# A change to a kernel

A Trainium2 kernel in raw Bass. Each change is traced through the code before it is run; then its result is given, and at the end why.

## The inputs

The reference program's inputs, by name, type and shape:

~~~text
x: float32 [50000, 128]
src: int32 [12500]
dst: int32 [12500]
edge_type_4: int32 [12500]
L0_gnn_W1_0: float32 [128, 128]
L0_gnn_W1_1: float32 [128, 128]
L0_gnn_b1: float32 [128]
L0_gnn_W2_0: float32 [128, 128]
L0_gnn_W2_1: float32 [128, 128]
L0_gnn_b2: float32 [128]
L1_gnn_W_msg: float32 [128, 128]
L1_gnn_b_msg: float32 [128]
L1_gnn_w_ih: float32 [384, 128]
L1_gnn_w_hh: float32 [384, 128]
L1_gnn_b_ih: float32 [384]
L1_gnn_b_hh: float32 [384]
L1_gnn_ln_gamma: float32 [128]
L1_gnn_ln_beta: float32 [128]
L2_gnn_W_rel: float32 [4, 128, 128]
L2_gnn_film_rel: float32 [4, 128, 256]
L2_gnn_h_bias: float32 [128]
L2_gnn_loop_w: float32 [128, 128]
L3_gnn_W_neigh: float32 [128, 128]
L3_gnn_b_neigh: float32 [128]
L3_gnn_W_self: float32 [128, 128]
L3_gnn_b_self: float32 [128]
~~~

## The kernel

This version passes the check below. Parts that the changes do not touch are left out, as marked.

~~~python
from contextlib import ExitStack
from functools import partial
import concourse.bass as bass
from concourse import mybir
F32 = mybir.dt.float32
F16 = mybir.dt.float16
BF16 = mybir.dt.bfloat16
I32 = mybir.dt.int32
ALU = mybir.AluOpType
ACT = mybir.ActivationFunctionType
P = 128
TPB = 4
BLK = P * TPB
# ... lines 14 to 16 left out
def cdiv(a, b):
    return -(-a // b)
def pipeline(eng, count, steps, depth):
    most = max(lag for lag, _ in steps)
    def position(i):
        for lag, fn in steps:
            b = i - lag
            if 0 <= b < count:
                fn(b, b % depth, b // depth)
    peeled = (1 + cdiv(max(most, 1), depth)) * depth
    end = (count - 1) // depth * depth
    if end <= peeled:
        for i in range(count + most):
            position(i)
        return
    for i in range(peeled):
        position(i)
    with eng.Fori(peeled // depth, end // depth) as n:
        for k in range(depth):
            for lag, fn in steps:
                fn(n * depth + (k - lag), (k - lag) % depth, n + (k - lag) // depth)
    for i in range(end, count + most):
        position(i)
def reused(b, slots):
    return not isinstance(b, int) or b >= slots
class Bench:
# ... lines 43 to 51 left out
    def sb(self, name, shape, dt=F32):
        return self.ctx.enter_context(self.nc.sbuf_tensor(f"{self.name}_{name}", shape, dt))
    def ps(self, name, shape=(P, BLK), dt=F32):
        return self.ctx.enter_context(self.nc.psum_tensor(f"{self.name}_{name}", list(shape), dt))
    def sem(self, name):
        self.used.append(self.nc.alloc_semaphore(f"{self.name}_{name}"))
        return self.used[-1]
    def sems(self, name, n):
        return [self.sem(f"{name}{i}") for i in range(n)]
    def settle(self, eng):
        eng.sem_inc(self.settled, 1)
# ... lines 63 to 65 left out
def flat(ap):
    return ap.rearrange("p t d -> p (t d)")
def tiles(ap):
    return ap.rearrange("p (t d) -> p t d", t=TPB)
def over_tiles(row):
    return row.unsqueeze(1).to_broadcast([P, TPB, P])
def block_rows(table, b, slots, tail=None):
    rows = table[bass.ds(b * BLK, BLK), :] if tail is None else table[bass.ds(b * BLK, tail * TPB), :]
    return rows.rearrange("(t p) d -> p t d", t=TPB) if slots else rows.rearrange("(p t) d -> p t d", t=TPB)
# ... lines 75 to 77 left out
        self.sums = w.sb(f"{name}_sums", [P, depth, TPB, 3])
# ... lines 79 to 113 left out
    def apply(self, nc, act, out, x, b, u, function=ACT.Relu):
# ... lines 115 to 119 left out
class Fetch:
    def __init__(self, w, name, depth, table, column, limit):
        self.index = w.sb(f"{name}_index", [P, depth, TPB], I32)
        self.copied = w.sem(f"{name}_copied")
        self.bench = w
        self.done = w.sems(f"{name}_done", depth)
        self.table, self.column, self.limit = table, column, limit
    def issue(self, nc, pool, out, b, u, r, half=None):
        if half != 1:
            self.name_rows(nc, pool, b, u, r)
        for t in halves(half):
            nc.gpsimd.indirect_dma_start(
                out=out[:, t], out_offset=None, in_=self.table,
                in_offset=bass.IndirectOffsetOnAxis(ap=self.index[:, u, t:t + 1], axis=0),
                bounds_check=self.limit - 1, oob_is_err=False).then_inc(self.done[u], 16)
    def name_rows(self, nc, pool, b, u, r):
        w = self.bench
        if reused(b, self.index.shape[1]):
            pool.wait_ge(self.done[u], 64 * r)
            w.settle(pool)
        nc.gpsimd.tensor_copy(self.index[:, u], self.column[:, bass.ds(b * TPB, TPB)]).then_inc(self.copied, 1)
        pool.wait_ge(self.copied, b + 1)
        w.settle(pool)
    def arrived(self, eng, u, r):
        eng.wait_ge(self.done[u], 64 * (r + 1))
def row_stage(nc, name, c, blocks, slots, source, out, *, gather=None, mend=None, keep=None, norm=True, extra=None,
              sums=None, update=None, message=None, message_scale=None, message_out=None,
              bias=None, relu=False, tail_in=None, tail_out=None, scatter=None):
    D = 6 if slots else 8
    with Bench(nc, name) as w:
# ... lines 150 to 152 left out
        hT = w.sb("hT", [P, D, BLK])
        y = w.sb("y", [P, D, TPB, P])
        msg = w.sb("msg", [P, D, TPB, P]) if message is not None else None
        window = w.sb("window", [P, D, TPB + 2, P]) if sums is not None else None
        same = w.sb("same", [P, D, TPB, 3, P]) if sums is not None else None
        p_t = [w.ps(f"p_t{i}") for i in range(2)]
        p_y = [w.ps(f"p_y{i}") for i in range(2)]
        p_m = [w.ps(f"p_m{i}") for i in range(2)]
        ln = Norm(w, "ln", D) if norm else None
        fetch = None
# ... lines 163 to 167 left out
        loaded = w.sems("loaded", D)
# ... lines 169 to 171 left out
        multiplied = w.sem("multiplied")
        y_ready = w.sem("y_ready")
        msg_ready = w.sem("msg_ready")
        y_stored = w.sems("y_stored", D)
# ... lines 176 to 200 left out
        ahead = 2 if fetch is not None else 0
# ... lines 202 to 257 left out
            def bring(b, u, r):
                if gather is not None:
                    slot_free(pool, b, u, r)
                else:
                    pool.wait_ge(loaded[u], 16 * loads * (r + 1))
                fetch.issue(nc, pool, x[:, u], b, u, r)
# ... lines 264 to 298 left out
        def _(dve):
            def statistics(b, u, r):
                input_ready(dve, u, r)
                ln.statistics(nc, dve, x[:, u], b, u)
            def finish(b, u, r):
# ... lines 304 to 319 left out
        def _(pe):
            def turn(b, u, r):
# ... lines 322 to 330 left out
            def multiply(b, u, r):
# ... lines 332 to 339 left out
                for t in range(TPB):
                    left = hT[:, u, t * P:(t + 1) * P]
                    if update is not None:
                        to = p_y[u % 2][:, t * P:(t + 1) * P]
# ... lines 344 to 353 left out
        def _(act):
            def lift(b, u, r):
# ... lines 356 to 368 left out
            def apply(b, u, r):
                input_ready(act, u, r)
                ln.apply(nc, act, hn[:, u], x[:, u], b, u).then_inc(norm_ready, 1)
            steps = []
# ... lines 373 to 378 left out
def mean_stage(nc, name, c, blocks, slots, source, weight, total):
    D = 4
    with Bench(nc, name) as w:
# ... lines 382 to 386 left out
        loaded = w.sems("loaded", D)
        h_ready = w.sem("h_ready")
        w_ready = w.sem("w_ready")
        multiplied = w.sem("multiplied")
        blk = w.block()
        @blk.sync
        def _(sp):
            def load(b, u, r):
# ... lines 395 to 400 left out
        def _(pool):
            def inverse(b, u, r):
# ... lines 403 to 405 left out
        def _(dve):
            def statistics(b, u, r):
# ... lines 408 to 415 left out
        def _(act):
            def rectify(b, u, r):
# ... lines 418 to 424 left out
        def _(pe):
            def add(b, u, r):
                pe.wait_ge(h_ready, b + 1)
                pe.wait_ge(w_ready, b + 1)
                for t in range(TPB):
                    first = isinstance(b, int) and b == 0 and t == 0
                    end = isinstance(b, int) and b == blocks - 1 and t == TPB - 1
                    last = nc.tensor.matmul(acc[:, 0:1], h[:, u, t], wt[:, u, t:t + 1], start=first, stop=end)
                last.then_inc(multiplied, 1)
            pipeline(nc.tensor, blocks, [(1, add)], D)
def gru_stage(nc, name, c, blocks, slots, source, out, *, mend=None, sums=None, message=None, message_out=None):
    D, H = 8, 4
    with Bench(nc, name) as w:
# ... lines 438 to 440 left out
        hT = w.sb("hT", [P, H, BLK])
# ... lines 442 to 445 left out
        sT = w.sb("sT", [P, 2, BLK]) if sums is not None or message is not None else None
# ... lines 447 to 449 left out
        yg = w.sb("yg", [P, 2, TPB, P])
        y = w.sb("y", [P, 2, TPB, P])
        if message is not None:
            msg = w.sb("msg", [P, H, TPB, P])
            p_m = w.ps("p_m")
# ... lines 455 to 462 stand in the diff
            p_q = w.ps("p_q")
            p_i = w.ps("p_i")
        G = 2 if message is None and sums is None else 1
        p_t, p_n = w.ps("p_t"), w.ps("p_n")
        p_r, p_z, p_y = ([w.ps(f"{n}{i}") for i in range(G)] for n in ("p_r", "p_z", "p_y"))
        ln, ln2 = Norm(w, "ln", D), Norm(w, "ln2", D)
        fetch = Fetch(w, "mend", D, mend[0], mend[1], mend[0].shape[0]) if mend is not None else None
        loads = 1
        loaded = w.sems("loaded", D)
        loaded_sums = w.sems("loaded_sums", H)
# ... lines 473 to 475 left out
        s = {n: w.sem(n) for n in names}
        stored = w.sems("stored", 2)
        msg_stored = w.sems("msg_stored", H)
        blk = w.block()
        ahead = 1 if fetch is not None else 0
        pool_helps = fetch is None
        more = 1 if pool_helps else 0
# ... lines 483 to 490 left out
        def _(sp):
            def load(b, u, r):
# ... lines 493 to 507 left out
            def store(b, u, r):
# ... lines 509 to 515 left out
            steps = [(0, load)]
# ... lines 517 to 530 left out
        def _(pool):
            def bring(b, u, r):
                pool.wait_ge(loaded[u], 16 * (r + 1))
                fetch.issue(nc, pool, x[:, u], b, u, r)
            def power(b, u, r):
# ... lines 536 to 541 left out
            def power2(b, u, r):
                ln2.power(nc, pool, c.minus_half, b, u)
            def shifts2(b, u, r):
                ln2.shifts(nc, pool, b, u)
            def shifts(b, u, r):
# ... lines 547 to 550 left out
            steps = [(0, bring)] if fetch is not None else []
# ... lines 552 to 557 left out
        def _(dve):
            def statistics(b, u, r):
                input_ready(dve, u, r)
                ln.statistics(nc, dve, x[:, u], b, u)
            def step(b, u, r):
# ... lines 563 to 566 left out
                nc.vector.scalar_tensor_tensor(uT[:, v], p_n[:, :], c.b_hn, rT[:, v], ALU.add, ALU.mult).then_inc(s["u_ready"], 1)
                if sums is not None:
                    dve.wait_ge(s["u_ready"], b + 1)
                    nc.vector.tensor_tensor(vT[:, v], p_i[:, :], uT[:, v], ALU.add).then_inc(s["v_ready"], 1)
            def blend(b, u, r):
                v, k = u % 2, u % H
                dve.wait_ge(s["n_ready"], b + 1)
                if not pool_helps:
                    nc.vector.tensor_tensor(dT[:, v], hT[:, k], nT[:, u % H], ALU.subtract).then_inc(s["d_ready"], 1)
# ... lines 576 to 579 left out
                if not add_turned:
                    dve.wait_ge(s["e_ready"], b + 1)
                    nc.vector.tensor_tensor(sT[:, v], eT[:, v], nT[:, k], ALU.add).then_inc(s["s_ready"], 1)
            def send(b, u, r):
# ... lines 584 to 589 left out
                nc.vector.tensor_tensor(msg[:, u % H], tiles(p_m[:, :]), over_tiles(c.b_msg), ALU.add).then_inc(s["msg_ready"], 1)
            def statistics2(b, u, r):
                dve.wait_ge(s["back"], b + 1)
                ln2.statistics(nc, dve, tiles(p_y[u % G][:, :]), b, u)
            def finish(b, u, r):
                v = u % 2
                dve.wait_ge(s["yn_ready"], b + 1)
                nc.vector.tensor_tensor(yg[:, v], yn[:, v], over_tiles(c.gamma), ALU.mult).then_inc(s["yg_ready"], 1)
                dve.wait_ge(s["yg_ready"], b + 1)
# ... lines 599 to 605 stand in the diff
                if reused(b, 2):
                    if isinstance(b, int):
                        dve.wait_ge(stored[v], 16 * (b // 2))
                    else:
                        dve.wait_ge(stored[v], r * (16 * (D // 2)) + 16 * (u // 2))
                nc.vector.tensor_tensor(y[:, v], left[:, v], xb[:, u], ALU.add).then_inc(s["y_ready"], 1)
# ... lines 612 to 618 stand in the diff
            def turn(b, u, r):
                pe.wait_ge(s["norm_ready"], b + 1)
                if reused(b, 1):
                    pe.wait_ge(s["hT_ready"], b)
                for t in range(TPB):
                    last = nc.tensor.transpose(p_t[:, t * P:(t + 1) * P], hn[:, u % H, t], c.ident[:, :])
                last.then_inc(s["turned"], 1)
            def sum_up(b, u, r):
                k = u % H
                if isinstance(b, int):
                    pe.wait_ge(loaded_sums[k], 32 * (b // H + 1))
# ... lines 630 to 643 stand in the diff
                k, v = u % H, u % 2
                pe.wait_ge(s["hT_ready"], b + 1)
                if sums is not None:
                    pe.wait_ge(s["tT_ready"], b + 1)
                if reused(b, G):
                    pe.wait_ge(s["sig"], b - G + 1)
# ... lines 650 to 661 stand in the diff
                    pe.wait_ge(s["msg_ready"], b)
                for t in range(TPB):
# ... lines 664 to 669 stand in the diff
                    pe.wait_ge(s["yn_ready"], b - G + 1)
                for t in range(TPB):
                    to, part = p_y[u % G][:, t * P:(t + 1) * P], slice(t * P, (t + 1) * P)
                    if add_turned:
                        nc.tensor.matmul(to, eT[:, u % 2, part], c.ident[:, :], start=True, stop=False)
                        last = nc.tensor.matmul(to, nT[:, u % H, part], c.ident[:, :], start=False, stop=True)
                    else:
                        last = nc.tensor.transpose(to, sT[:, u % 2, part], c.ident[:, :])
                last.then_inc(s["back"], 1)
            steps = [(ahead + more + 6, back), (ahead + 2, turn)]
# ... lines 680 to 685 stand in the diff
        @blk.scalar
        def _(act):
            def lift(b, u, r):
                act.wait_ge(s["turned"], b + 1)
                if reused(b, H):
                    act.wait_ge(s["d_ready"], b - H + 1)
# ... lines 692 to 703 stand in the diff
                if reused(b, 2):
                    act.wait_ge(s["u_ready"], b - 1)
                nc.scalar.activation(rT[:, v], p_r[u % G][:, :], ACT.Sigmoid, bias=c.b_r)
                if reused(b, H):
                    act.wait_ge(s["e_ready"], b - H + 1)
                nc.scalar.activation(zT[:, u % H], p_z[u % G][:, :], ACT.Sigmoid, bias=c.b_z).then_inc(s["sig"], 1)
            def candidate(b, u, r):
                v = u % 2
                act.wait_ge(s["v_ready" if sums is not None else "u_ready"], b + 1)
                if reused(b, H):
                    act.wait_ge(s["back"], b - H + 1)
                nc.scalar.activation(nT[:, u % H], (vT if sums is not None else uT)[:, v], ACT.Tanh, bias=c.b_n).then_inc(s["n_ready"], 1)
            def scale(b, u, r):
                if reused(b, 2):
                    act.wait_ge(s["yg_ready"], b - 1)
                ln2.apply(nc, act, yn[:, u % 2], tiles(p_y[u % G][:, :]), b, u, ACT.Identity).then_inc(s["yn_ready"], 1)
            def apply(b, u, r):
# ... lines 721 to 723 left out
                ln.apply(nc, act, hn[:, u % H], x[:, u], b, u).then_inc(s["norm_ready"], 1)
            steps = [(ahead + 3, lift)]
            if sums is not None:
# ... lines 727 to 734 stand in the diff
        hT = w.sb("hT", [P, 2, 2, BLK])
        rel = w.sb("rel", [P, D, BLK], I32)
        hm = w.sb("hm", [P, 2, 2, NREL, BLK])
        ms = w.sb("ms", [P, 2, TPB, P])
        gm = w.sb("gm", [P, 2, TPB, P])
# ... lines 740 to 746 stand in the diff
        norm_ready = w.sem("norm_ready")
        turned = w.sem("turned")
        hT_ready = w.sem("hT_ready")
        masked = w.sem("masked")
        multiplied = w.sem("multiplied")
        ms_ready = w.sem("ms_ready")
# ... lines 753 to 765 stand in the diff
                sp.dma_start(rel[:, u], c.relation_row[:, bass.ds(b * BLK, BLK)].to_broadcast([P, BLK])).then_inc(loaded[u], 16)
            def store(b, u, r):
# ... lines 768 to 787 stand in the diff
                for k in range(2):
                    dve.wait_ge(hT_ready, b * 2 + k + 1)
                    if reused(b, 2):
                        dve.wait_ge(multiplied, b * 2 + k - 3)
                    for q in range(NREL):
# ... lines 793 to 798 stand in the diff
                dve.wait_ge(multiplied, b * 2 + 2)
                dve.wait_ge(ms_ready, b + 1)
                nc.vector.tensor_tensor(gm[:, v], f[:, :, 0], ms[:, v], ALU.mult).then_inc(gm_ready, 1)
                dve.wait_ge(gm_ready, b + 1)
# ... lines 803 to 809 stand in the diff
                for k in range(2):
                    pe.wait_ge(norm_ready, b * 2 + k + 1)
                    if reused(b, 1):
                        pe.wait_ge(hT_ready, b * 2 + k - 1)
                    for t in range(TPB):
                        last = nc.tensor.transpose(p_t[k][:, t * P:(t + 1) * P], hn[:, u % 2, k, t], c.ident[:, :])
                    last.then_inc(turned, 1)
# ... lines 817 to 836 stand in the diff
                for k in range(2):
# ... lines 838 to 861 stand in the diff
    with Bench(nc, name) as w:
        x = w.sb("x", [P, D, TPB, P])
        y = w.sb("y", [P, D, TPB, P])
        hn = w.sb("hn", [P, H, TPB, P])
        hT = w.sb("hT", [P, H, BLK])
        aT = w.sb("aT", [P, H, BLK])
        h2 = w.sb("h2", [P, H, TPB, P])
        p_t, p_a, p_y = ([w.ps(f"{n}{i}") for i in range(2)] for n in ("p_t", "p_a", "p_y"))
        acc = w.ps("acc")
# ... lines 871 to 873 left out
        loaded, stored = w.sems("loaded", D), w.sems("stored", D)
        norm_ready, turned, hT_ready, a_done, aT_ready, y_done, y_ready, h2_ready, summed = (
            w.sem(n) for n in ("norm_ready", "turned", "hT_ready", "a_done", "aT_ready", "y_done", "y_ready", "h2_ready",
# ... lines 877 to 879 left out
        def _(sp):
            def load(b, u, r):
                if reused(b, D):
                    sp.wait_ge(y_ready, b - D + 1)
                    w.settle(sp)
                if tail is not None and isinstance(b, int) and b == blocks - 1:
                    sp.dma_start(x[0:tail, u], block_rows(source, b, False, tail)).then_inc(loaded[u], 16)
                else:
                    sp.dma_start(x[:, u], block_rows(source, b, False)).then_inc(loaded[u], 16)
            def store(b, u, r):
                sp.wait_ge(y_ready, b + 1)
                w.settle(sp)
                sp.dma_start(block_rows(out, b, False), y[:, u]).then_inc(stored[u], 16)
            pipeline(nc.sync, blocks, [(0, load), (7, store)], D)
            for u in range(D):
                sp.wait_ge(stored[u], 16 * cdiv(blocks - u, D))
                w.settle(sp)
        @blk.gpsimd
        def _(pool):
            def power(b, u, r):
                ln.power(nc, pool, c.minus_half, b, u)
            def power2(b, u, r):
                ln2.power(nc, pool, c.minus_half, b, u)
            def shifts(b, u, r):
                ln.shifts(nc, pool, b, u)
            def shifts2(b, u, r):
                ln2.shifts(nc, pool, b, u)
            def beside(b, u, r, in_turn):
                every = 2
                e = b // every if isinstance(b, int) else r * (D // every) + u // every
# ... lines 910 to 916 stand in the diff
                        if e * 2 + half >= blocks:
                            side.block(nc, pool, e, e % side.D, e // side.D, half, in_turn)
# ... lines 919 to 928 left out
        def _(dve):
            def lift(b, u, r):
# ... lines 931 to 933 left out
                nc.vector.tensor_copy(hT[:, u % H], p_t[u % 2][:, :]).then_inc(hT_ready, 1)
            def finish(b, u, r):
# ... lines 936 to 939 left out
                nc.vector.scalar_tensor_tensor(flat(y[:, u]), p_y[u % 2][:, :], 0.0, flat(x[:, u]), ALU.max,
                                               ALU.add).then_inc(y_ready, 1)
            def statistics(b, u, r):
                dve.wait_ge(loaded[u], 16 * (r + 1))
                ln.statistics(nc, dve, x[:, u], b, u)
            def statistics2(b, u, r):
                dve.wait_ge(y_ready, b + 1)
# ... lines 947 to 949 left out
        def _(act):
            def rectify(b, u, r):
# ... lines 952 to 954 left out
                nc.scalar.activation(aT[:, u % H], p_a[u % 2][:, :], ACT.Relu, bias=c.b1_col[:, :]).then_inc(aT_ready, 1)
            def apply2(b, u, r):
                if reused(b, H):
                    act.wait_ge(summed, b - H + 1)
                ln2.apply(nc, act, h2[:, u % H], y[:, u], b, u).then_inc(h2_ready, 1)
            def apply(b, u, r):
                act.wait_ge(loaded[u], 16 * (r + 1))
# ... lines 962 to 968 stand in the diff
        def _(pe):
            def sum_up(b, u, r):
# ... lines 971 to 976 left out
            def turn(b, u, r):
# ... lines 978 to 983 left out
            def second(b, u, r):
                pe.wait_ge(aT_ready, b + 1)
                if reused(b, 2):
                    pe.wait_ge(y_ready, b - 1)
                for t in range(TPB):
                    to = p_y[u % 2][:, t * P:(t + 1) * P]
# ... lines 990 to 992 left out
            def first(b, u, r):
# ... lines 994 to 996 left out
                nc.tensor.matmul(p_a[u % 2][:, :], c.weights["W1_0"][:, :], hT[:, u % H], start=True, stop=True).then_inc(a_done, 1)
            pipeline(nc.tensor, blocks, [(7, sum_up), (2, turn), (4, second), (3, first)], D)
def last_nodes_stage(nc, name, c, blocks, source, out, layers, tail):
    D, H = 8, 4
    with Bench(nc, name) as w:
        xs = [w.sb(f"x{k}", [P, D, TPB, P]) for k in range(3)]
        hn = [w.sb(f"hn{k}", [P, H, TPB, P]) for k in range(2)]
        hT = [w.sb(f"hT{k}", [P, H, BLK]) for k in range(2)]
# ... lines 1005 to 1007 left out
        loaded, stored = w.sems("loaded", D), w.sems("stored", D)
        norm_ready, turned, hT_ready, multiplied, x_ready = (
            w.sems(n, 2) for n in ("norm_ready", "turned", "hT_ready", "multiplied", "x_ready"))
# ... lines 1011 to 1017 left out
        def _(sp):
            def load(b, u, r):
# ... lines 1020 to 1022 left out
                sp.dma_start(xs[0][:, u], block_rows(source, b, False)).then_inc(loaded[u], 16)
            def store(b, u, r):
                sp.wait_ge(x_ready[1], b + 1)
                w.settle(sp)
                if tail is not None and isinstance(b, int) and b == blocks - 1:
                    sp.dma_start(block_rows(out, b, False, tail), xs[2][0:tail, u]).then_inc(stored[u], 16)
                else:
                    sp.dma_start(block_rows(out, b, False), xs[2][:, u]).then_inc(stored[u], 16)
            pipeline(nc.sync, blocks, [(0, load), (10, store)], D)
            for u in range(D):
                sp.wait_ge(stored[u], 16 * cdiv(blocks - u, D))
                w.settle(sp)
        @blk.gpsimd
        def _(pool):
            def power(k, b, u, r):
# ... lines 1038 to 1044 stand in the diff
            def add(k, b, u, r):
                dve.wait_ge(multiplied[k], b + 1)
                if reused(b, D):
                    if k == 0:
                        dve.wait_ge(x_ready[1], b - D + 1)
                    else:
                        dve.wait_ge(stored[u], 16 * r)
                nc.vector.tensor_tensor(flat(xs[k + 1][:, u]), p_y[k][u % 2][:, :], flat(xs[k][:, u]), ALU.add).then_inc(x_ready[k], 1)
            def statistics(k, b, u, r):
                input_ready(dve, k, b, u, r)
                lns[k].statistics(nc, dve, xs[k][:, u], b, u)
            pipeline(nc.vector, blocks, [(4, partial(add, 0)), (8, partial(add, 1)), (0, partial(statistics, 0)),
                                         (4, partial(statistics, 1))], D)
        @blk.scalar
        def _(act):
            def lift(k, b, u, r):
                act.wait_ge(turned[k], b + 1)
                if reused(b, H):
                    act.wait_ge(multiplied[k], b - H + 1)
                nc.scalar.activation(hT[k][:, u % H], p_t[k][u % 2][:, :], ACT.Copy).then_inc(hT_ready[k], 1)
            def apply(k, b, u, r):
                input_ready(act, k, b, u, r)
# ... lines 1067 to 1074 stand in the diff
                pe.wait_ge(norm_ready[k], b + 1)
                if reused(b, 2):
                    pe.wait_ge(hT_ready[k], b - 1)
                for t in range(TPB):
                    last = nc.tensor.transpose(p_t[k][u % 2][:, t * P:(t + 1) * P], hn[k][:, u % H, t], c.ident[:, :])
                last.then_inc(turned[k], 1)
            def multiply(k, b, u, r):
                update, bias = layers[k]
# ... lines 1083 to 1085 left out
                for t in range(TPB):
                    to = p_y[k][u % 2][:, t * P:(t + 1) * P]
                    nc.tensor.matmul(to, c.first_row[:, :], bias, start=True, stop=False)
                    last = nc.tensor.matmul(to, hT[k][:, u % H, t * P:(t + 1) * P], update, start=False, stop=True)
                last.then_inc(multiplied[k], 1)
# ... lines 1091 to 1097 left out
def constants_phase(nc, c, args):
    with Bench(nc, "const") as w:
        loaded, made, fixed = w.sem("loaded"), w.sem("made"), w.sem("fixed")
# ... lines 1101 to 1149 left out
def degree_phase(nc, c):
    D, T = 4, c.tiles
    with Bench(nc, "deg") as w:
# ... lines 1153 to 1203 left out
        def _(pe):
            def add(b, u, r):
                pe.wait_ge(hot, b + 1)
                for k in range(2):
                    last = nc.tensor.matmul(p_deg[k][:, :], hot_hi[:, u, k], hot_lo[:, u, k],
                                            start=isinstance(b, int) and b == 0, stop=isinstance(b, int) and b == T - 1)
                last.then_inc(added, 1)
# ... lines 1211 to 1221 left out
def same_phase(nc, c, dst_line, dst_columns):
    D = 4
    with Bench(nc, "same") as w:
        line = w.sb("line", [P, D, P + BLK], I32)
        same = w.sb("same", [P, D, TPB, 3, P])
        match = w.sb("match", [P, D, TPB, 2, P])
        seen = w.sb("seen", [P, D, TPB, 2, P])
        before = w.sb("before", [P, D, TPB])
        away = w.sb("away", [P, D, TPB])
        loaded = w.sems("loaded", D)
# ... lines 1232 to 1235 left out
        fetch = Fetch(w, "fetch", D, c.table, dst_columns, c.table.shape[0])
# ... lines 1237 to 1242 left out
            def bring(b, u, r):
                if reused(b, D):
                    pool.wait_ge(taken, b - D + 1)
                fetch.issue(nc, pool, got[:, u], b, u, r)
# ... lines 1247 to 1342 left out
def spread_sums_phase(nc, name, c):
    T = c.tiles
    with Bench(nc, name) as w:
        msg = w.sb("msg", [P, T, P])
# ... lines 1347 to 1350 left out
        loaded, paired, pair_free, summed, lifted, total_free = (
            w.sem(n) for n in ("loaded", "paired", "pair_free", "summed", "lifted", "total_free"))
# ... lines 1353 to 1380 left out
        def _(pe):
            spread = pe.value_load(c.spread[0:1, 0:1])
            with pe.If(spread != 0):
                with pe.Fori(0, T) as j:
                    pe.wait_ge(lifted, j + 1)
                    w.settle(pe)
                    def add(i, start, stop):
                        pe.wait_ge(paired, j * T + i + 1)
                        w.settle(pe)
                        return nc.tensor.matmul(p_total[:, :], pair[:, :], msg[:, bass.ds(i, 1)], start=start, stop=stop)
# ... lines 1391 to 1412 left out
    D = 4
# ... lines 1414 to 1446 left out
    D = 4
# ... lines 1448 to 1450 left out
        self.fetch = Fetch(w, "fetch", self.D, c.table, c.src, c.table.shape[0])
# ... lines 1452 to 1468 left out
def columns_phase(nc, c):
    with Bench(nc, "cols") as w:
        t = w.sb("t", [P, c.tiles])
        n = w.sb("n", [P, c.tiles])
        least, some, power, dis = (w.sb(name, [P, 2, c.tiles]) for name in ("least", "some", "power", "dis"))
# ... lines 1474 to 1497 left out
def gate_bias_phase(nc, c):
    with Bench(nc, "gbias") as w:
# ... lines 1500 to 1503 left out
        link, multiplied = w.sem("link"), w.sem("multiplied")
        blk = w.block()
        @blk.vector
        def _(dve):
            nc.vector.tensor_tensor(nodes[:, :], c.total_nodes[:, 0:1], c.total_nodes[:, 1:2], ALU.add).then_inc(link, 1)
            dve.wait_ge(link, 1)
            nc.vector.tensor_tensor(part[:, :], nodes[:, :], c.total_slots[:, :], ALU.add).then_inc(link, 1)
            dve.wait_ge(link, 2)
            nc.vector.tensor_scalar(mean[:, :], part[:, :], 1.0 / c.nodes, None, ALU.mult).then_inc(link, 1)
            dve.wait_ge(multiplied, 1)
            nc.vector.tensor_tensor(c.g_sum[:, :], p_g[:, 0:3], c.g_ih[:, :], ALU.add).then_inc(link, 1)
# ... lines 1515 to 1517 left out
        def _(pe):
# ... lines 1519 to 1521 left out
            last.then_inc(multiplied, 1)
def build(nc, args, out):
# ... lines 1524 to 1526 left out
    c.tiles = args["src_columns"].shape[1]
    c.edge_blocks = c.tiles // TPB
    c.node_blocks = cdiv(c.nodes, BLK)
    slots = c.tiles * P
# ... lines 1531 to 1533 left out
    def dram(name, shape, dt=F32):
        return nc.dram_tensor(name, list(shape), dt, kind="Internal").ap()
    edge_rows, node_rows = [slots, P], [c.node_blocks * BLK, P]
# ... lines 1537 to 1543 stand in the diff
    c.weight_dram = dram("weight_dram", [P * BLK])
    c.relation_row = args["relation_line"]
    c.dst_line = args["dst_line"]
    with ExitStack() as ctx:
        def sb(name, shape, dt=F32):
            return ctx.enter_context(nc.sbuf_tensor(name, shape, dt))
        T = c.tiles
        c.weights = {name: sb(f"w_{name}", [P, cols]) for name, cols in WEIGHTS}
        c.rows = {name: sb(f"r_{name}", [P, P]) for name in ROWS}
        c.w_ih, c.w_hh, c.w_rel, c.w_film = (c.weights[n] for n in ("w_ih", "w_hh", "w_rel", "w_film"))
# ... lines 1554 to 1557 left out
        c.first_row, c.b1_col = sb("first_row", [P, P]), sb("b1_col", [P, 1])
        c.ident, c.earlier_t = sb("ident", [P, P]), sb("earlier", [P, 2 * P])
# ... lines 1560 to 1567 left out
        c.src_row, c.dst_row, c.write_at, c.mend_at = (sb(n, [P, T], I32) for n in ("src_row", "dst_row", "write_at", "mend_at"))
# ... lines 1569 to 1572 left out
        W = {n: t[:, :] for n, t in c.weights.items()}
        L = {n: t[:, :] for n, t in c.rows.items()}
        dst_cols = c.dst[:, 1:T + 1]
        E, N = c.edge_blocks, c.node_blocks
# ... lines 1577 to 1587 left out
        row_stage(nc, "d0a", c, E, True, x, d_h1, gather=c.dst_row, keep=d_x0, update=W["W1_0"], bias=L["b1"], relu=True,
                  sums=c.msg)
        row_stage(nc, "s0b", c, E, True, s_h1, s_x1, mend=(d_h1, c.mend_at), norm=False, extra=s_x0, update=W["W2_0"],
                  bias=L["b2"], relu=True, message=W["W2_1"], message_scale=c.minus_norm, message_out=c.msg)
        spread_sums_phase(nc, "sum2", c)
        row_stage(nc, "d0b", c, E, True, d_h1, d_x1, norm=False, extra=d_x0, update=W["W2_0"], bias=L["b2"], relu=True,
                  sums=c.msg)
        mean_stage(nc, "meand", c, E, True, d_x1, c.slot_weight, c.total_slots[:, :])
        gate_bias_phase(nc, c)
        gru_stage(nc, "s1", c, E, True, s_x1, s_x2, mend=(d_x1, c.mend_at), message=W["W_msg"], message_out=c.msg)
# ... lines 1598 to 1605 stand in the diff
        spread_sums_phase(nc, "sum5", c)
        last_nodes_stage(nc, "n2", c, N, n_x2, out, ((W["loop_w"], L["h_bias"]), (W["W_self"], c.b_last[:, :])), tail)
        row_stage(nc, "d3", c, E, True, d_x3, out, update=W["W_self"], bias=c.b_last[:, :], sums=c.msg, scatter=c.write_at)
def kernel(**inputs):
# ... lines 1610 to 1614 left out
    nodes, edges = a["x"].shape[0], a["src"].shape[0]
# ... lines 1616 to 1642 left out
~~~

## The check

Each version is built for the chip and then run in the instruction-level simulator with its race detector on. The run must end, and the outputs must be finite and agree with the reference within bounds. A version can fail by a data race, a semaphore race, a deadlock, NaN or inf, wrong values, a read of memory that it has not written, or a refusal by the build. The simulator fills memory that was never written with NaN and refuses most reads of bytes that still belong to an earlier tile.

## Change 1, to the kernel above

~~~diff
--- before.py
+++ after.py
@@ -455,8 +455,7 @@
         if sums is not None:
             window = w.sb("window", [P, H, TPB + 2, P])
             same = w.sb("same", [P, H, TPB, 3, P])
-            tT = w.sb("tT", [P, 2, BLK])
-            tR = w.sb("tR", [P, D, BLK])
+            tT = w.sb("tT", [P, D, BLK])
             vT = w.sb("vT", [P, 2, BLK])
             yt = w.sb("yt", [P, 2, TPB, P])
             p_s = w.ps("p_s")
@@ -599,7 +598,7 @@
                 left = yg
                 if sums is not None:
                     dve.wait_ge(s["tR_ready"], b + 1)
-                    nc.vector.tensor_tensor(yt[:, v], yg[:, v], tiles(tR[:, u]), ALU.add).then_inc(s["yt_ready"], 1)
+                    nc.vector.tensor_tensor(yt[:, v], yg[:, v], tiles(p_q[:, :]), ALU.add).then_inc(s["yt_ready"], 1)
                     dve.wait_ge(s["yt_ready"], b + 1)
                     left = yt
                 dve.wait_ge(s["xb_ready"], b + 1)
@@ -612,7 +611,7 @@
             steps = [(ahead + more + 6, statistics2), (ahead + more + 5, blend), (ahead + 4, step), (ahead, statistics)]
             if message is not None:
                 steps.append((ahead + 4, send))
-            steps.append((ahead + more + 7, finish))
+            steps.insert(0 if sums is not None else len(steps), (ahead + more + 7, finish))
             pipeline(nc.vector, blocks, steps, D)
         @blk.tensor
         def _(pe):
@@ -630,14 +629,10 @@
                 else:
                     pe.wait_ge(loaded_sums[k], r * (32 * (D // H)) + 32 * (u // H + 1))
                 if reused(b, 1):
-                    pe.wait_ge(s["tR_ready"], b)
+                    pe.wait_ge(s["tT_ready"], b)
                 for t in range(TPB):
                     for v in range(3):
-                        nc.tensor.matmul(p_s[:, t * P:(t + 1) * P], window[:, k, t + v], same[:, k, t, v],
-                                         start=(v == 0), stop=(v == 2))
-                for t in range(TPB):
-                    for v in range(3):
-                        last = nc.tensor.matmul(p_q[:, t * P:(t + 1) * P], same[:, k, t, v], window[:, k, t + v],
+                        last = nc.tensor.matmul(p_s[:, t * P:(t + 1) * P], window[:, k, t + v], same[:, k, t, v],
                                                 start=(v == 0), stop=(v == 2))
                 last.then_inc(s["summed"], 1)
             def gates(b, u, r):
@@ -650,12 +645,12 @@
                 for g, to in ((0, p_r[u % G]), (1, p_z[u % G])):
                     last = nc.tensor.matmul(to[:, :], c.w_hh[:, g * P:(g + 1) * P], hT[:, k], start=True, stop=(sums is None))
                     if sums is not None:
-                        nc.tensor.matmul(to[:, :], c.w_ih[:, g * P:(g + 1) * P], tT[:, v], start=False, stop=True)
+                        nc.tensor.matmul(to[:, :], c.w_ih[:, g * P:(g + 1) * P], tT[:, u], start=False, stop=True)
                 if reused(b, 1):
                     pe.wait_ge(s["v_ready" if sums is not None else "u_ready"], b)
                 last = nc.tensor.matmul(p_n[:, :], c.w_hh[:, 2 * P:3 * P], hT[:, k], start=True, stop=True)
                 if sums is not None:
-                    last = nc.tensor.matmul(p_i[:, :], c.w_ih[:, 2 * P:3 * P], tT[:, v], start=True, stop=True)
+                    last = nc.tensor.matmul(p_i[:, :], c.w_ih[:, 2 * P:3 * P], tT[:, u], start=True, stop=True)
                 last.then_inc(s["gates"], 1)
             def messages(b, u, r):
                 if reused(b, 1):
@@ -664,6 +659,12 @@
                     last = nc.tensor.matmul(p_m[:, t * P:(t + 1) * P], hT[:, u % H, t * P:(t + 1) * P], message,
                                             start=True, stop=True)
                 last.then_inc(s["msg_mult"], 1)
+            def sums_back(b, u, r):
+                if reused(b, 1):
+                    pe.wait_ge(s["yt_ready"], b)
+                for t in range(TPB):
+                    last = nc.tensor.transpose(p_q[:, t * P:(t + 1) * P], tT[:, u, t * P:(t + 1) * P], c.ident[:, :])
+                last.then_inc(s["tR_ready"], 1)
             def back(b, u, r):
                 pe.wait_ge(s["e_ready" if add_turned else "s_ready"], b + 1)
                 if reused(b, G):
@@ -680,6 +681,8 @@
             if sums is not None:
                 steps.append((ahead + 2, sum_up))
             steps.append((ahead + 3, gates))
+            if sums is not None:
+                steps.append((ahead + more + 6, sums_back))
             if message is not None:
                 steps.append((ahead + 3, messages))
             pipeline(nc.tensor, blocks, steps, D)
@@ -692,12 +695,9 @@
                 nc.scalar.activation(hT[:, u % H], p_t[:, :], ACT.Copy).then_inc(s["hT_ready"], 1)
             def lift_sums(b, u, r):
                 act.wait_ge(s["summed"], b + 1)
-                if reused(b, 2):
-                    act.wait_ge(s["gates"], b - 1)
-                nc.scalar.activation(tT[:, u % 2], p_s[:, :], ACT.Copy).then_inc(s["tT_ready"], 1)
-                if reused(b, D):
-                    act.wait_ge(s["yt_ready"], b - D + 1)
-                nc.scalar.activation(tR[:, u], p_q[:, :], ACT.Copy).then_inc(s["tR_ready"], 1)
+                if reused(b, D):
+                    act.wait_ge(s["tR_ready"], b - D + 1)
+                nc.scalar.activation(tT[:, u], p_s[:, :], ACT.Copy).then_inc(s["tT_ready"], 1)
             def sigmoids(b, u, r):
                 v = u % 2
                 act.wait_ge(s["gates"], b + 1)
@@ -727,8 +727,8 @@
                 steps.append((ahead + 3, lift_sums))
             steps += [(ahead + 5, candidate), (ahead + 4, sigmoids), (ahead + 1, apply), (ahead + more + 6, scale)]
             pipeline(nc.scalar, blocks, steps, D)
-def film_stage(nc, name, c, blocks, sources, dests, message_out):
-    D = 4
+def film_stage(nc, name, c, blocks, sources, mend, dests, message_out, out):
+    D = 6
     with Bench(nc, name) as w:
         xs = w.sb("xs", [P, D, 2, TPB, P])
         hn = w.sb("hn", [P, 2, 2, TPB, P])
@@ -740,7 +740,8 @@
         gb = w.sb("gb", [P, 2, TPB, P])
         msg = w.sb("msg", [P, D, TPB, P])
         p_t = [w.ps(f"p_t{i}") for i in range(2)]
-        p_m = [w.ps(f"p_m{i}") for i in range(2)]
+        y = w.sb("y", [P, D, TPB, P])
+        p_m, p_u = w.ps("p_m"), w.ps("p_u")
         p_f = [w.ps(f"p_f{i}", (P, TPB * 2 * P)) for i in range(2)]
         lns = [Norm(w, f"ln{k}", D) for k in range(2)]
         loaded = w.sems("loaded", D)
@@ -753,13 +754,19 @@
         gm_ready = w.sem("gm_ready")
         gb_ready = w.sem("gb_ready")
         msg_ready = w.sem("msg_ready")
+        y_ready = w.sem("y_ready")
         stored = w.sems("stored", D)
+        y_stored = w.sems("y_stored", D)
+        fetch = Fetch(w, "mend", D, mend[0], mend[1], mend[0].shape[0])
+        ahead = 2
         blk = w.block()
         @blk.sync
         def _(sp):
             def load(b, u, r):
                 if reused(b, D):
                     sp.wait_ge(masked, b * 2 - 2 * D + 2)
+                    w.settle(sp)
+                    sp.wait_ge(y_ready, b - D + 1)
                     w.settle(sp)
                 sp.dma_start(xs[:, u, 0], block_rows(sources, b, True)).then_inc(loaded[u], 16)
                 sp.dma_start(xs[:, u, 1], block_rows(dests, b, True)).then_inc(loaded[u], 16)
@@ -768,20 +775,29 @@
                 sp.wait_ge(msg_ready, b + 1)
                 w.settle(sp)
                 sp.dma_start(block_rows(message_out[P:, :], b, True), msg[:, u]).then_inc(stored[u], 16)
-            pipeline(nc.sync, blocks, [(0, load), (4, store)], D)
+                sp.wait_ge(y_ready, b + 1)
+                w.settle(sp)
+                sp.dma_start(block_rows(out, b, True), y[:, u]).then_inc(y_stored[u], 16)
+            pipeline(nc.sync, blocks, [(0, load), (ahead + 5, store)], D)
             for u in range(D):
                 sp.wait_ge(stored[u], 16 * cdiv(blocks - u, D))
                 w.settle(sp)
+                sp.wait_ge(y_stored[u], 16 * cdiv(blocks - u, D))
+                w.settle(sp)
         @blk.gpsimd
         def _(pool):
+            def bring(b, u, r):
+                pool.wait_ge(loaded[u], 48 * (r + 1))
+                fetch.issue(nc, pool, xs[:, u, 0], b, u, r)
             def inverse(b, u, r):
                 for k in range(2):
                     lns[k].inverse(nc, pool, c.minus_half, b, u)
-            pipeline(nc.gpsimd, blocks, [(0, inverse)], D)
+            pipeline(nc.gpsimd, blocks, [(0, bring), (ahead, inverse)], D)
         @blk.vector
         def _(dve):
             def statistics(b, u, r):
                 dve.wait_ge(loaded[u], 48 * (r + 1))
+                fetch.arrived(dve, u, r)
                 for k in range(2):
                     lns[k].statistics(nc, dve, xs[:, u, k], b, u)
             def mask(b, u, r):
@@ -793,6 +809,11 @@
                         last = nc.vector.scalar_tensor_tensor(hm[:, u % 2, k, q], rel[:, u], float(q), hT[:, u % 2, k],
                                                               ALU.is_equal, ALU.mult)
                     last.then_inc(masked, 1)
+            def add(b, u, r):
+                dve.wait_ge(multiplied, b * 2 + 1)
+                if reused(b, D):
+                    dve.wait_ge(y_stored[u], 16 * r)
+                nc.vector.tensor_tensor(flat(y[:, u]), p_u[:, :], flat(xs[:, u, 0]), ALU.add).then_inc(y_ready, 1)
             def finish(b, u, r):
                 f = p_f[u % 2][:, :].rearrange("p (t k d) -> p t k d", t=TPB, k=2)
                 v = u % 2
@@ -803,7 +824,7 @@
                 if reused(b, 2):
                     dve.wait_ge(msg_ready, b - 1)
                 nc.vector.tensor_tensor(gb[:, v], f[:, :, 1], gm[:, v], ALU.add).then_inc(gb_ready, 1)
-            pipeline(nc.vector, blocks, [(2, mask), (4, finish), (0, statistics)], D)
+            pipeline(nc.vector, blocks, [(ahead + 4, add), (ahead + 2, mask), (ahead + 4, finish), (ahead, statistics)], D)
         @blk.tensor
         def _(pe):
             def turn(b, u, r):
@@ -817,20 +838,28 @@
             def multiply(b, u, r):
                 for k in range(2):
                     pe.wait_ge(masked, b * 2 + k + 1)
-                    if reused(b, 2):
-                        pe.wait_ge(ms_ready if k == 0 else gb_ready, b - 1)
+                    if k == 0:
+                        if reused(b, 1):
+                            pe.wait_ge(ms_ready, b)
+                            pe.wait_ge(y_ready, b)
+                        for t in range(TPB):
+                            to = p_u[:, t * P:(t + 1) * P]
+                            nc.tensor.matmul(to, c.first_row[:, :], c.rows["h_bias"][:, :], start=True, stop=False)
+                            nc.tensor.matmul(to, hT[:, u % 2, 0, t * P:(t + 1) * P], c.weights["loop_w"][:, :], start=False, stop=True)
+                    elif reused(b, 2):
+                        pe.wait_ge(gb_ready, b - 1)
                     for t in range(TPB):
                         for q in range(NREL):
                             left = hm[:, u % 2, k, q, t * P:(t + 1) * P]
                             if k == 0:
-                                last = nc.tensor.matmul(p_m[u % 2][:, t * P:(t + 1) * P], left, c.w_rel[:, q * P:(q + 1) * P],
+                                last = nc.tensor.matmul(p_m[:, t * P:(t + 1) * P], left, c.w_rel[:, q * P:(q + 1) * P],
                                                         start=(q == 0), stop=(q == NREL - 1))
                             else:
                                 last = nc.tensor.matmul(p_f[u % 2][:, t * 2 * P:(t + 1) * 2 * P], left,
                                                         c.w_film[:, q * 2 * P:(q + 1) * 2 * P],
                                                         start=(q == 0), stop=(q == NREL - 1))
                     last.then_inc(multiplied, 1)
-            pipeline(nc.tensor, blocks, [(3, multiply), (1, turn)], D)
+            pipeline(nc.tensor, blocks, [(ahead + 3, multiply), (ahead + 1, turn)], D)
         @blk.scalar
         def _(act):
             def lift(b, u, r):
@@ -838,24 +867,26 @@
                     act.wait_ge(turned, b * 2 + k + 1)
                     if reused(b, 2):
                         act.wait_ge(masked, b * 2 - 4 + k + 1)
+                        act.wait_ge(multiplied, b * 2 - 4 + k + 1)
                     nc.scalar.activation(hT[:, u % 2, k], p_t[k][:, :], ACT.Copy).then_inc(hT_ready, 1)
             def apply(b, u, r):
                 if reused(b, 2):
                     act.wait_ge(turned, b * 2 - 2)
                 act.wait_ge(loaded[u], 48 * (r + 1))
+                fetch.arrived(act, u, r)
                 for k in range(2):
                     lns[k].apply(nc, act, hn[:, u % 2, k], xs[:, u, k], b, u).then_inc(norm_ready, 1)
             def copy_m(b, u, r):
                 act.wait_ge(multiplied, b * 2 + 1)
                 if reused(b, 2):
                     act.wait_ge(gm_ready, b - 1)
-                nc.scalar.activation(flat(ms[:, u % 2]), p_m[u % 2][:, :], ACT.Copy).then_inc(ms_ready, 1)
+                nc.scalar.activation(flat(ms[:, u % 2]), p_m[:, :], ACT.Copy).then_inc(ms_ready, 1)
             def rectify(b, u, r):
                 act.wait_ge(gb_ready, b + 1)
                 if reused(b, D):
                     act.wait_ge(stored[u], 16 * r)
                 nc.scalar.activation(flat(msg[:, u]), flat(gb[:, u % 2]), ACT.Relu).then_inc(msg_ready, 1)
-            pipeline(nc.scalar, blocks, [(4, copy_m), (2, lift), (1, apply), (4, rectify)], D)
+            pipeline(nc.scalar, blocks, [(ahead + 4, copy_m), (ahead + 2, lift), (ahead + 1, apply), (ahead + 4, rectify)], D)
 def first_nodes_stage(nc, name, c, start, blocks, source, out, total, tail, job):
     D, H = 8, 4
     source, out = source[start * BLK:, :], out[start * BLK:, :]
@@ -910,7 +941,7 @@
                 if not isinstance(e, int) or e < c.edge_blocks:
                     side.block(nc, pool, e, u // every, r, u % every, in_turn)
             def program(in_turn):
-                pipeline(nc.gpsimd, blocks, [(0, power), (5, power2), (0, shifts), (5, shifts2),
+                pipeline(nc.gpsimd, blocks, [(0, power), (0, shifts), (5, power2), (5, shifts2),
                                              (0, partial(beside, in_turn=in_turn))], D)
                 for e in range(blocks // 2, c.edge_blocks):
                     for half in range(2):
@@ -962,7 +993,7 @@
                 if reused(b, H):
                     act.wait_ge(turned, b - H + 1)
                 ln.apply(nc, act, hn[:, u % H], x[:, u], b, u).then_inc(norm_ready, 1)
-            pipeline(nc.scalar, blocks, [(4, rectify), (6, apply2), (1, apply)], D)
+            pipeline(nc.scalar, blocks, [(4, rectify), (1, apply), (6, apply2)], D)
             act.wait_ge(summed, blocks)
             nc.scalar.activation(total, acc[:, 0:1], ACT.Copy)
         @blk.tensor
@@ -1038,7 +1069,7 @@
                 lns[k].power(nc, pool, c.minus_half, b, u)
             def shifts(k, b, u, r):
                 lns[k].shifts(nc, pool, b, u)
-            pipeline(nc.gpsimd, blocks, [(0, partial(power, 0)), (4, partial(power, 1)), (0, partial(shifts, 0)),
+            pipeline(nc.gpsimd, blocks, [(0, partial(power, 0)), (0, partial(shifts, 0)), (4, partial(power, 1)),
                                          (4, partial(shifts, 1))], D)
         @blk.vector
         def _(dve):
@@ -1067,8 +1098,8 @@
                 if reused(b, H):
                     act.wait_ge(turned[k], b - H + 1)
                 lns[k].apply(nc, act, hn[k][:, u % H], xs[k][:, u], b, u).then_inc(norm_ready[k], 1)
-            pipeline(nc.scalar, blocks, [(3, partial(lift, 0)), (7, partial(lift, 1)), (5, partial(apply, 1)),
-                                         (1, partial(apply, 0))], D)
+            pipeline(nc.scalar, blocks, [(3, partial(lift, 0)), (7, partial(lift, 1)), (1, partial(apply, 0)),
+                                         (5, partial(apply, 1))], D)
         @blk.tensor
         def _(pe):
             def turn(k, b, u, r):
@@ -1537,7 +1568,6 @@
     s_x0, s_h1, s_x1, s_x2, s_x3 = (dram(f"s_{n}", edge_rows) for n in ("x0", "h1", "x1", "x2", "x3"))
     d_x0, d_h1, d_x1, d_x2, d_x3 = (dram(f"d_{n}", edge_rows) for n in ("x0", "h1", "x1", "x2", "x3"))
     n_x1, n_x2 = (dram(f"n_{n}", node_rows) for n in ("x1", "x2"))
-    s_x2m = dram("s_x2m", edge_rows)
     c.msg = dram("msg", [slots + 2 * P, P])
     c.same_dram = dram("same_dram", [slots, 3 * P])
     c.table = dram("table", [P * BLK, 4])
@@ -1598,8 +1628,7 @@
         spread_sums_phase(nc, "sum3", c)
         gru_stage(nc, "d1", c, E, True, d_x1, d_x2, sums=c.msg)
         gru_stage(nc, "n1", c, N, False, n_x1, n_x2)
-        row_stage(nc, "s2", c, E, True, s_x2, s_x3, mend=(d_x2, c.mend_at), keep=s_x2m, update=W["loop_w"], bias=L["h_bias"])
-        film_stage(nc, "f2", c, E, s_x2m, d_x2, c.msg)
+        film_stage(nc, "f2", c, E, s_x2, (d_x2, c.mend_at), d_x2, c.msg, s_x3)
         spread_sums_phase(nc, "sum4", c)
         row_stage(nc, "d2", c, E, True, d_x2, d_x3, update=W["loop_w"], bias=L["h_bias"], sums=c.msg)
         row_stage(nc, "s3", c, E, True, s_x3, None, mend=(d_x3, c.mend_at), message=W["W_neigh"], message_out=c.msg)
~~~

### Trace

1. Hunks, in order.
- gru buffers: `tR` goes and `tT` grows from 2 to D=8 slots.
- `finish` reads `p_q` instead of `tR[:, u]`, and moves to the front of the DVE steps when `sums` is given.
- `sum_up` drops the `p_q` matmuls and waits `tT_ready` instead of `tR_ready`. `gates` reads `tT[:, u]`.
- New `sums_back` on PE transposes `tT` into `p_q` and increments `tR_ready`. `lift_sums` now waits `tR_ready` and writes only `tT`.
- film: D goes from 4 to 6; `y`, `p_u`, `y_ready`, `y_stored` and a `Fetch` are added; `p_m` becomes one bank; the lags of the old Pool, DVE, PE and ACT steps shift by `ahead = 2`, and the store's goes from 4 to `ahead + 5`; the load, store, statistics, multiply, lift, apply and copy_m waits change.
- first_nodes and last_nodes: step order on Pool and ACT.
- build: `s_x2m` and the s2 row stage go; film takes s_x2, the mend pair and s_x3.

2. gru arithmetic. `p_s` holds window.T @ same, features by rows; the old `p_q` was same.T @ window, which is its transpose. Transposing each 128-column part of `tT[:, u]` gives the same [row, d] data. The operands are SBUF fp32 with `c.ident`, and the output is a PSUM bank. `tiles(p_q)` beside `yg` is one PSUM input and one SBUF input, so the VectorE limit of one PSUM tensor input holds.

3. Does `sums_back(b)` read `tT` without a wait? It has no `tT_ready` wait of its own. `gates(b)`, at lag 3 on the same queue, waits `tT_ready >= b + 1`; `sums_back` comes at lag 7 (ahead=0, more=1). A passed wait precedes it on PE.

4. Slot reuse of `tT`: `lift_sums(8)` waits `tR_ready >= 1`, which is the transposes of block 0. Its `gates` reads came earlier on PE, and the Trainium skill's TensorE page states that MATMULs start and complete in program order. The removed `gates` wait guarded the two-slot ring, which is gone. `p_s` reuse: `sum_up(b)` waits `tT_ready >= b`, so ACT has read block b-1. `p_q` reuse: `sums_back(b)` waits `yt_ready >= b`, DVE's read of b-1.

5. A gru cycle? PE position i: back(i-7), turn(i-2), sum_up(i-2), gates(i-3), sums_back(i-7). DVE: finish(i-8), statistics2(i-7), blend(i-6), step(i-4), statistics(i). sums_back(i-7) needs finish(i-8), DVE's first act at i. That needs sums_back(i-8) and scale(i-8), both at position i-1. gates(i-3) needs step(i-4) at DVE i, behind statistics2(i-7), which needs back(i-7), PE's first act at i. lift_sums(i-3) needs sums_back(i-11), PE position i-4. Every edge points earlier. At block 0, sums_back has no `yt_ready` wait, and finish(0) waits `tR_ready >= 1`.

6. gru space: `tT` is now 16 KiB against 4 + 16 KiB before. Banks are unchanged.

7. film PSUM: p_t 2, p_m 1, p_u 1, p_f 2 x 4 KiB = 4 banks; eight in all, as before. SBUF grows by xs 8, rel 4, msg 4 and y 12 KiB, 28 KiB plus small tiles; NREL and the constants are left out, so no total can be formed.

8. film parity: `u % 2` rings need an even D, and 6 is even. SP has lag 7, so peeled = (1 + 2) * 6 = 18 and the first loop store is b = 11. DVE has lag 6, peeled 12, so the first loop add is b = 6, r = 1, waiting `y_stored[0] >= 16`, the store of block 0.

9. Mended input. `bring` waits `loaded[u] >= 48 * (r + 1)`, three loads, then gathers into `xs[:, u, 0]`. Statistics and apply both call `fetch.arrived`, 64 * (r + 1). Index reuse waits `done` at 64 * r. add comes after statistics on DVE. Could load(6) overwrite slot 0 too early? It waits `masked >= 2` (both halves normalised, and statistics had waited for the gather) and `y_ready >= 1` (add(0) has read the slot). Both are followed by `settle`.

10. Multiply at k=0. `masked >= 2b + 1` follows the DVE wait on `hT_ready`, so `hT[:, u % 2, 0]` is written. Each `p_u` column part opens with start and closes before the next part opens; clearing bits leaves finished data alone. The increment on the last `p_m` matmul comes after all `p_u` matmuls. `add` waits `2b + 1`. Rewriting waits `ms_ready >= b` and `y_ready >= b`, so both single banks are free.

11. `hT` gains PE as a reader. lift(b), k=0, waits `multiplied >= 2b - 3`; for b=2 that is 1, block 0's k=0 products with the loop weights included. The new reader is covered.

12. film cycle check. ACT at i: copy_m(i-6), lift(i-4), apply(i-3), rectify(i-6). PE: multiply(i-5), turn(i-3). DVE: add(i-6), mask(i-4), finish(i-6), statistics(i-2). multiply(i-5) needs copy_m(i-6) and add(i-6), each first on its engine and needing only multiply(i-6). mask(i-4) needs lift(i-4), behind copy_m; lift needs multiply(i-6). rectify(i-6) needs finish(i-6), after mask and so after lift. load(i) needs add(i-6); bring(i) needs load(i); inverse(i-2) needs statistics(i-2), whose gather was issued at i-2. add(6) needs store(0) at SP position 7, while load(6) needs add(0). No edge closes a ring.

13. Values. s2 gave x plus the loop product plus bias, unless left-out lines differ; film uses the same weights, with the bias through `first_row` as in last_nodes, and `ln.apply` with its default Relu, as row_stage calls it. The end waits cover `stored` and `y_stored`. After the change s_x2m has no printed reader.

14. Reordered steps. Does shifts straight after power lose a gap? At positions 0 to 4 of the old order power2 has no block, so shifts(0) already followed power(0) directly in a version that passes. In last_nodes the same holds for positions 0 to 3. On ACT, apply(i-1) needs shifts(i-1) at Pool i-1 and turned from block i-5, both earlier; apply2(i-6) merely follows it. In last_nodes apply0(i-1) needs statistics0(i-1) at DVE i-1, behind add1(i-9), which is long fed.

15. Weighing: the riskiest new access is PE's read of `hT` in film beside ACT's rewrite, closed by `act.wait_ge(multiplied, b * 2 - 4 + k + 1)`. Next is the single `p_u` bank, closed by `pe.wait_ge(y_ready, b)`. What remains is the unseen SBUF total of film and the bodies of Norm. The forecast is a pass.

Verdict before the run: it passes the check (chance of passing: 81 in 100).

### Result

The version passed the check.

## Why change 1 passed

A near version deadlocked:

~~~text
DeadlockException: Deadlock detected!
simulate(): machine quiescent with 35 timeline(s) still parked — deadlock:
  core 0 I-20453: parked on SemWait { wait: SyncWait { sync_type: semaphore, id: 133, ant_name: Some("d1_y_ready"), wait_mode: sem_ge_imm, wait_value: Some(1), wait_reg: None }, receive_overhead_ns: 0 }
  core 0 I-20720: parked on SemWait { wait: SyncWait { sync_type: semaphore, id: 105, ant_name: Some("d1_ln2_var_ready"), wait_mode: sem_ge_imm, wait_value: Some(2), wait_reg: None }, receive_overhead_ns: 35 }
[cut]
~~~

From that version to this one:

~~~diff
--- before.py
+++ after.py
@@ -612,5 +612,5 @@
             if message is not None:
                 steps.append((ahead + 4, send))
-            steps.append((ahead + more + 7, finish))
+            steps.insert(0 if sums is not None else len(steps), (ahead + more + 7, finish))
             pipeline(nc.vector, blocks, steps, D)
         @blk.tensor
@@ -680,7 +680,8 @@
             steps = [(ahead + more + 6, back), (ahead + 2, turn)]
             if sums is not None:
-                steps.insert(0, (ahead + more + 6, sums_back))
                 steps.append((ahead + 2, sum_up))
             steps.append((ahead + 3, gates))
+            if sums is not None:
+                steps.append((ahead + more + 6, sums_back))
             if message is not None:
                 steps.append((ahead + 3, messages))
~~~

In `gru_stage` with `sums`, the riskiest place is the single bank `p_q`. `sums_back(b)` waits `yt_ready >= b`, which `finish(b-1)` supplies, while `statistics2(b)` waits for `back(b)`. For d1, `ahead` is 0 and `more` is 1.

In the near version PE begins position 8 with `sums_back(1)`, and DVE has `finish(0)` last, behind `statistics2(1)`. So `sums_back(1)` needs `finish(0)`, which needs `statistics2(1)`, which needs `back(1)`, queued on PE behind `sums_back(1)`. The message fits: the likely pair of parked waits is the store on `d1_y_ready` at 1 (`finish(0)` never ran) and Pool on `d1_ln2_var_ready` at 2 (`statistics2(1)` never ran). The PE and DVE waits themselves are cut.

Here `steps.insert(0 if sums is not None else len(steps), ...)` puts `finish(i-8)` first on DVE, and `sums_back(i-7)` follows `back` and `gates` on PE. Either move alone removes this printed ring, but neither alone was run. The rule comes from the code: a queue serves its steps in list order, so a wait must not need work behind itself through another queue. The simulator pass settles nothing about the chip.

The trace in hindsight. The forecast was right. Step 5 decided it: it tests the `sums_back` and `finish` order and names "DVE's first act at i".

Its "Every edge points earlier" is false: `sums_back(i-7)` to `finish(i-8)`, `gates(i-3)` to `step(i-4)` and `statistics2(i-7)` to `back(i-7)` stay in position i, and only list order saves them. It also omits `finish`'s wait on `xb_ready`, whose producer is left out.

Step 12's "needing only multiply(i-6)" is false: `copy_m` also waits `gm_ready` at b-1, from `finish(i-8)`, and `add` waits `y_stored`; both are earlier. Step 1 is wrong to list `copy_m` among the changed waits: its waits stay, and only its source changes, from `p_m[u % 2]` to `p_m`.

Steps 7, 13 and 14 lean on left-out lines (constants, the s2 body, Norm). The pass settles film's space and those orders in the simulator.

To carry over. When a step that waits on another engine's later step is added to an in-order pipeline, write both engines' step lists for one position and check that no wait needs work queued behind it, same-position edges included.
